# A change to a kernel

A Trainium2 kernel in raw Bass. Each change is traced through the code before it is run; then its result is given, and at the end why.

## The inputs

The reference program's inputs, by name, type and shape:

~~~text
x: float32 [4, 512, 256]
ctx_1024: float32 [4, 1601, 256]
L0_attn_Wq: float32 [256, 1024]
L0_attn_Wk: float32 [256, 1024]
L0_attn_Wv: float32 [256, 1024]
L0_attn_Wo: float32 [1024, 256]
L0_attn_bo: float32 [256]
L0_attn_rel_pos_bias: float32 [16, 256]
L0_xattn_Wq: float32 [256, 256]
L0_xattn_bq: float32 [256]
L0_xattn_Wkv: float32 [512, 256]
L0_xattn_bkv: float32 [512]
L0_xattn_q_gamma: float32 [16]
L0_xattn_k_gamma: float32 [16]
L0_ffn_classifier_weight: float32 [40, 256]
L0_ffn_e_score_correction_bias: float32 [40]
L0_ffn_gate_up_proj: float32 [40, 256, 256]
L0_ffn_down_proj: float32 [32, 256, 128]
~~~

## The kernel

This version passes the check below. Parts that the changes do not touch are left out, as marked.

~~~python
import math
from collections import namedtuple
from contextlib import ExitStack
import concourse.bass as bass
from concourse import mybir
F32 = mybir.dt.float32
F32R = mybir.dt.float32r
I32 = mybir.dt.int32
ALU = mybir.AluOpType
ACT = mybir.ActivationFunctionType
AX = mybir.AxisListType
P = 128
B, T, D = 4, 512, 256
# ... lines 14 to 21 left out
M_KEYS = 1601
XD = D // H
E_ROUTED, E_ALL, TOP_K, INTER = 32, 40, 6, 128
# ... lines 25 to 44 left out
def rsqrt(dve, chain, out, x, tmp, done=None):
    chain.then_wait(dve.tensor_scalar(out.bitcast(I32), x.bitcast(I32), -0.5, float(RSQRT_MAGIC),
                                      ALU.mult, ALU.add))
    for step in range(3):
# ... lines 49 to 53 left out
        if step == 2 and done is not None:
# ... lines 55 to 57 left out
def layernorm(dve, chain, out, x, tiles, stats, mean_var, var, rstd, tmp, done=None):
# ... lines 59 to 66 left out
    for t in range(tiles):
        last = dve.tensor_scalar(out[:, t, :], x[:, t, :], mean_var[:, t, 0:1], rstd[:, t:t + 1],
                                 ALU.subtract, ALU.mult)
        if done is not None and t % TT == TT - 1:
            last.then_inc(done, 1)
    return last
def self_attention(nc, held, x, wq, wk, wv, wo, bo, bias_rev, ext_scratch, x1, rows, slots):
# ... lines 74 to 76 left out
    SLOTS = 6
# ... lines 78 to 110 left out
    with ExitStack() as ctx:
# ... lines 112 to 132 left out
        probs = sb("probs", [P, SLOTS, T])
# ... lines 134 to 188 left out
        def weights_split(eng, n, lo, end):
            for i, piece in enumerate(LOW_ORDER):
# ... lines 191 to 217 left out
        def run_sync(sp, first_loads):
            sp.dma_start(xn[:], x[0].rearrange("(t p) d -> p t d", p=P)).then_inc(xn_in, 16)
            sp.dma_start(ext[:, P:P + BIAS_LEN], bias_rev).then_inc(bias_in, 16)
            for n, (r, w) in enumerate(zip(raw, (wq, wk, wv))):
# ... lines 222 to 268 left out
        def run_gpsimd(pool):
# ... lines 270 to 276 left out
            for s in range(STEPS * B):
                b, i = divmod(s, STEPS)
                for t in (2 * s, 2 * s + 1):
# ... lines 280 to 282 left out
                    pool.tensor_scalar(probs[:, t % SLOTS, 0:w], probs[:, t % SLOTS, 0:w],
# ... lines 284 to 288 left out
        def run_tensor(pe):
# ... lines 290 to 297 left out
            def fill(this):
# ... lines 299 to 307 left out
                elif kind in ("q", "k"):
                    which = "qk".index(kind)
# ... lines 310 to 341 left out
            def products(s):
# ... lines 343 to 345 left out
                for n, (u, v) in enumerate(((q_hi, k_hi), (q_hi, k_lo), (q_lo, k_hi))):
# ... lines 347 to 352 left out
            def turn(t):
# ... lines 354 to 357 left out
                for k in range(r + 1):
                    last = pe.transpose(ptr[t % 2][:, k * P:(k + 1) * P],
                                        probs[:, t % SLOTS, k * P:(k + 1) * P], ident[:])
# ... lines 361 to 377 left out
            for s in range(FIRST, LAST):
# ... lines 379 to 385 left out
                if value_step(s) is not None:
                    times_v(value_step(s))
        def run_scalar(act):
# ... lines 389 to 406 left out
            def exps(t):
# ... lines 408 to 410 left out
                act.activation(probs[:, t % SLOTS, 0:w], probs[:, t % SLOTS, 0:w], ACT.Exp,
# ... lines 412 to 437 left out
        def run_vector(dve, first_halves, first_norm):
# ... lines 439 to 459 left out
            def biased(t):
# ... lines 461 to 464 left out
                if t >= SLOTS:
                    dve.wait_ge(pt_psum, t - SLOTS + 1)
                dve.wait_ge(s_psum, t + 3 if r == 0 else t + 1)
                dve.tensor_tensor_reduce(out=probs[:, t % SLOTS, 0:w], in0=scores_at(t),
# ... lines 469 to 491 left out
                    newton()
                elif n <= 2 * TT + 3:
                    t = n - TT - 4
                    last = dve.tensor_scalar(xn[:, t, :], xn[:, t, :], mean_var[:, t, 0:1],
                                             rstd[:, t:t + 1], ALU.subtract, ALU.mult)
                    if t == TT - 1:
                        last.then_inc(xn_ready, 1)
            dve.memset(ext[:, 0:P], MASKED).then_inc(ext_done, 1)
            dve.wait_ge(bias_in, 16)
            dve.tensor_copy(ext[:, P + BIAS_LEN:],
                            ext[:, P + BIAS_LEN - 1:P + BIAS_LEN].to_broadcast([H, BIAS_LEN])
                            ).then_inc(ext_done, 1)
            for n in range(2 * TT + 4):
                norm_x(0, n)
            def weight_low(piece):
                n, lo, end = W_PIECES[piece]
                dve.wait_ge(w_hi_done, piece + 1)
                dve.tensor_tensor(w_lo[n][:, :, lo:end], raw[n][:, :, lo:end],
                                  w_hi[n][:, :, lo:end].bitcast(F32), ALU.subtract).then_inc(w_ready, 1)
            weight_low(0)
            for this in fills_of(FIRST):
                low(this)
            weight_low(1)
            weight_low(4)
            for s in range(FIRST + 1, LAST):
                if s in (-2, -1):
                    weight_low(s + 4)
                b, i = divmod(s, STEPS)
                if 0 <= s < STEPS * B:
                    biased(2 * s)
                    biased(2 * s + 1)
                if s in (0, 1, 2):
                    weight_low(s + 5)
                if 0 <= s - LAG_T < STEPS * B:
                    t = 2 * (s - LAG_T)
                    h, r, w = tile_of(t)
                    dve.wait_ge(pt_psum, t + 1)
                    if t // (2 * TT) >= 2:
                        dve.wait_ge(o_psum, t // (2 * TT) - 1)
                    dve.tensor_copy(pt_blocks(h, r), turned(t)).then_inc(pt_even, 1)
                if 0 <= s < STEPS * B:
                    dve.wait_ge(exp_ready, 2 * s + 2)
                    dve.reciprocal(recip[:, 2 * i:2 * i + 2], sums[:, 2 * i:2 * i + 2]
                                   ).then_inc(recip_ready, 1)
                for this in fills_of(s):
                    low(this)
                if value_step(s) is not None:
                    pair = value_step(s)
                    if pair >= OUTS:
                        dve.wait_ge(fill_psum, fill_at["y", (pair - OUTS) // PAIRS, TT - 1] + 1)
                    dve.wait_ge(o_psum, pair + 1)
                    dve.tensor_copy(ot[:, pair % OUTS, :], po[:]).then_inc(ot_ready, 1)
                if s == HALVES_AT:
                    first_halves(dve)
                if s == NORM_AT:
                    first_norm(dve)
                if 0 <= b < B - 1 and 0 <= i - NORM_X_AT < 2 * TT + 4:
                    norm_x(b + 1, i - NORM_X_AT)
        def weights_used(eng):
            eng.wait_ge(fill_psum, fill_at["k", B - 1, PAIRS - 1] + 1)
        def finished(eng):
            eng.wait_ge(fill_psum, len(what))
            eng.wait_ge(fill_out, dve_out[-1])
            eng.wait_ge(x1_out, 16 * B)
            eng.wait_ge(filled, 16 * (STEPS * B + 1 + TOP_K * TILES // 2))
        def psum_left(eng):
            eng.wait_ge(fill_out, dve_out[-1])
        return Programs(run_sync, run_gpsimd, run_tensor, run_scalar, run_vector), weights_used, finished, psum_left
def cross_attention(nc, held, finished, psum_left, x1, ctx_t, wq_t, bq, wkv_t, bkv, q_gamma, k_gamma, x2, cls_t, score_bias, rows,
                    picked, sent):
    SAFE = 40.0
    ROWS = 2 * XD
    QUADS = H // 4
    KT = -(-M_KEYS // P)
    GROUPS = [(0, 4), (4, 8), (8, 12), (12, KT)]
    KB_OF = [0, 1, 0, 2]
    SLOTS = QUADS * KT
    LAG_PV = 2
    RING = 6
    TURNED = 3
# ... lines 572 to 583 stand in the diff
             ("qt", 2), ("qt", 3), ("kt", 5)]
    BRANCH_AT = 20
    BEHIND_AT = 0
    BEHIND = [("kt", 6), ("kt", 7), ("kt", 8), ("kt", 9), ("kt", 10), ("kt", 11), ("kt", 12), ("qt", 4), ("qt", 5), ("qt", 6), ("qt", 7)]
    BEHIND_END = BEHIND_AT + len(BEHIND)
# ... lines 589 to 602 stand in the diff
    ROUTE_NORM_AT = {(B - 2, 38): 0, (B - 1, 1): 1, (B - 1, 17): 2}
    ROUTE_EXP_AT = {(B - 2, 48): 0, (B - 1, 12): 1, (B - 1, 28): 2}
    ROUTE_STORE_AT = {(B - 1, 5): 0, (B - 1, 20): 1, (B - 1, 36): 2}
    SEND_FROM = 2
    SEND_LAG = 3
    SENDS_IN_16 = 24
    WEIGHTS_AT = (B - 1, 21)
    MORE_CONSTS_AT = (B - 2, 44)
    HUGE = 3.0e38
    FAR = 1.0e6
    def rows_of(c):
        return min(P, M_KEYS - c * P)
    def quad(j):
        b, r = divmod(j, SLOTS)
# ... lines 617 to 628 stand in the diff
    for s, step in enumerate(FIRST):
# ... lines 630 to 638 stand in the diff
                steps[b, s] = ("o", (b * SLOTS + s) // KT - 1, None)
    steps.update(ROUTE)
    def step_of(b, s):
        return steps.get((b, s))
    loads, x_loads, cuts, squares_q, cuts_q = {}, {}, {}, {}, {}
    lows_q = {}
    rms_parts, norms_k, splits, q_parts, q_norms, q_gains, x_norms = {}, {}, {}, {}, {}, {}, {}
    def put(table, b, s, what):
        table.setdefault((b, s), []).append(what)
    for s, g in ((5, 4), (8, 5), (12, 6)):
        put(loads, -1, s, (0, g))
    for s, g in ((1, 2), (6, 3), (10, 4), (13, 5), (18, 6)):
        put(cuts, -1, s, (0, g))
    for g, at in enumerate(((3, 4, 5), (16, 18, 19), (22, 23, 24))):
        for part, s in enumerate(at):
            put(rms_parts, -1, s, (0, g, part))
    for part in range(3):
        put(rms_parts, 0, part, (0, 3, part))
        put(q_parts, -1, 11 + part, (0, part))
    put(squares_q, -1, 9, 0)
    put(q_norms, -1, 15, 0)
    put(q_gains, -1, 15, 0)
    put(cuts_q, -1, 16, (0, 0))
    put(lows_q, -1, 17, (0, 0))
    put(cuts_q, 0, 5, (0, 1))
    for c in range(KT):
        put(norms_k, -1 if c < 8 else 0, c + 8 if c < 8 else c - 8, (0, c))
        put(splits, -1 if c < 8 else 0, c + 8 if c < 8 else c - 8, (0, c))
    put(loads, -1, 18, (1, 0))
    put(loads, -1, 22, (1, 1))
    put(x_loads, -1, 24, 1)
    put(loads, 0, 7, (1, 2))
    put(loads, 0, 8, (1, 3))
    put(cuts, 0, 6, (1, 0))
# ... lines 673 to 707 stand in the diff
            return kind in ("kt", "qt", "x", "kv")
        return kind in ("kt", "qt") and batch > 0 and (b, s) not in CHANGES
    fill_at, bank_at, left_by, holder = {}, {}, {}, {}
    act_out, dve_out, prepared, before, fill_no = {}, {}, {}, {}, {}
    first_held = {}
    n_act = n_dve = 0
    for b in range(-1, B + 1):
        if b == 0:
            first_held = dict(holder)
        for s in slots_of(b):
            group = (b * SLOTS + s - LAG_PV) // KT if b >= 0 else -1
            if b >= 0 and group >= 0 and (b * SLOTS + s - LAG_PV) % KT == 0:
                left_by[group] = holder.get(6 + group % 2)
            if step_of(b, s) is None:
                continue
            kind, i, batch = step_of(b, s)
            f = len(fill_at)
            bank = PRO_BANKS[f % 8] if b < 0 else 7 - group % 2
            fill_at[b, s], bank_at[f], before[f] = f, bank, holder.get(bank)
            holder[bank] = f
            if by_scalar(b, s):
                n_act += 1
            else:
                n_dve += 1
            act_out[f], dve_out[f] = n_act, n_dve
            if kind in ("kv", "kt", "x", "q", "qt"):
                prepared[batch], fill_no[batch, kind, i] = f, f
    def fill_of(batch, kind, i):
        return fill_no[batch, kind, i]
    with ExitStack() as ctx:
        def sb(name, shape, dt=F32):
            return ctx.enter_context(nc.sbuf_tensor("xa_" + name, shape, dt))
        def sem(name):
            return held.enter_context(nc.semaphore("xa_" + name))
        maxima = sb("maxima", [P, H, TT, 2])
        wkv_hi = sb("wkv_hi", [P, KD, 2 * D], F32R)
        wkv_lo = sb("wkv_lo", [P, KD, 2 * D], F32R)
        x_sb = sb("x", [P, TT, D])
        raw = [sb(f"raw{i}", [P, KD, 2 * P]) for i in range(2)]
        ct_hi = [sb(f"ct_hi{i}", [P, KD, 2 * P], F32R) for i in range(2)]
        ct_lo = [sb(f"ct_lo{i}", [P, KD, 2 * P], F32R) for i in range(2)]
        xn = sb("xn", [P, TT, D])
        wq_sb = sb("wq", [P, KD, D])
        bq_row = sb("bq", [P, D])
        bkv_row = sb("bkv", [P, 2 * D])
        gammas = sb("gammas", [P, 2, XD])
        gain = sb("gain", [P, XD])
        bound = sb("bound", [P, 1])
        unsafe = sb("unsafe", [P, 1], I32)
        ident = sb("ident", [P, P])
        ones = sb("ones", [P, P], F32R)
        stats = sb("stats", [P, TT, 6])
        mean_var = sb("mean_var", [P, TT, 2])
        var = sb("var", [P, TT])
        rstd = sb("rstd", [P, TT])
        tmp = sb("tmp", [P, TT])
        xt = sb("xt", [P, KD, T])
        place_i = sb("place_i", [P, ROUTED * TT, TOP_K], I32)
        k_area = sb("k_area", [P, 14, D])
        qb = sb("qb", [P, 2, TT, D // 2])
        q_lo = sb("q_lo", [P, TT, D], F32R)
        k_aug, v_one = [None, None], [None, None]
        v_one[0] = sb("v_one0", [P, KT, H, XD + 1])
        k_tok = [sb(f"k_tok{i}", [P, H, ROWS], F32R) for i in range(TURNED)]
        kb = [k_area[:, 0:4, :], k_area[:, 4:8, :], k_area[:, 8:9, :]]
        sq = k_area[:, 9:14, :]
        k_aug[0] = sb("k_aug0", [P, QUADS, M_KEYS + 1], F32R)
        k_aug[1] = sb("k_aug1", [P, QUADS, M_KEYS + 1], F32R)
        q_aug = [sb(f"q_aug{i}", [P, Q_RING, T], F32R) for i in range(2)]
        v_one[1] = sb("v_one1", [P, KT, H, XD + 1])
        probs = sb("probs", [P, RING, 2, T])
        q_shift = sb("q_shift", [P, QUADS, T], F32R)
        o_sb = sb("o", [P, T])
        o_norm = sb("o_norm", [P, TT, 4, XD])
        rec = sb("rec", [P, TT, 4])
        square_sum = [sb(f"square_sum{i}", [P, 4 * H]) for i in range(2)]
        rms = [sb(f"rms{i}", [P, 4 * H]) for i in range(4)]
        rms_q = sb("rms_q", [P, TT * H])
        rms_tmp = [sb(f"rms_tmp{i}", [P, 4 * H]) for i in range(2)]
        q_hi = xt[:].rearrange("p c t -> p (c t)").rearrange("p (t d) -> p t d", t=TT).bitcast(F32R)
# ... lines 788 to 804 left out
        at = ROUTED * TT * ROW
# ... lines 806 to 867 left out
        def sq_at(c):
            return 4 if c == KT - 1 else c % 4
# ... lines 870 to 895 left out
        def run_sync(sp, first_weights):
# ... lines 897 to 900 left out
            for b in range(-1, B + 1):
                for s in slots_of(b):
                    if 1 <= b < B and s == STORE_AT:
# ... lines 904 to 908 left out
                    for batch, g in loads.get((b, s), ()):
                        load(sp, batch, g)
                    for batch in x_loads.get((b, s), ()):
# ... lines 912 to 927 left out
                    if (b, s) == WEIGHTS_AT:
                        sp.wait_ge(pv_done, (B - 1) * SLOTS)
# ... lines 930 to 934 left out
        def run_gpsimd(pool, more_consts):
            chain = Chain(pool, pool_chain)
            def cut(batch, g):
# ... lines 938 to 940 left out
                pool.wait_ge(prep_psum, fill_of(before_b, "kv", min(2 * before_g + 1, KT - 1)) + 1)
# ... lines 942 to 945 left out
            def square_k(batch, c):
                m, g, i = rows_of(c), c // 4, c % 4
                pool.wait_ge(k_out, batch * KT + c + 1)
                if i == 0 and c < KT - 1 and batch * 4 + g >= 1:
# ... lines 950 to 952 left out
            def norm_k(batch, c):
# ... lines 954 to 956 left out
                pool.tensor_tensor(heads, heads, rms[g][0:m, i * H:(i + 1) * H].unsqueeze(2)
                                   .to_broadcast([m, H, XD]), ALU.mult).then_inc(kn_ready, 1)
                pool.wait_ge(kn_ready, batch * KT + c + 1)
            def split_k(batch, c):
                m, g, i = rows_of(c), c // 4, c % 4
                slot = (batch * KT + c) % TURNED
                if c >= TURNED:
                    pool.wait_ge(prep_psum, fill_of(batch, "kt", c - TURNED) + 1)
                elif batch >= 1:
                    pool.wait_ge(prep_psum, fill_of(batch - 1, "kt", KT + c - TURNED) + 1)
                heads = kb[KB_OF[g]][0:m, i, :].rearrange("p (h d) -> p h d", h=H)
                chain.then_wait(pool.tensor_copy(k_tok[slot][0:m, :, 0:XD], heads))
                pool.tensor_tensor(k_tok[slot][0:m, :, XD:ROWS], heads,
                                   k_tok[slot][0:m, :, 0:XD].bitcast(F32), ALU.subtract
                                   ).then_inc(k_tok_ready, 1)
            def cut_q(batch, half):
                if half == 0:
                    pool.wait_ge(q_ready, batch + 1)
                else:
                    pool.wait_ge(prep_psum, fill_of(batch, "qt", 3) + 1)
                n = TT * H // 2
                twice = (q_heads[:, half * n:(half + 1) * n, :].unsqueeze(2)
                         .to_broadcast([P, n, 2, XD]))
                hi, lo = (q.rearrange("p t (h a d) -> p (t h) a d", a=2, d=XD)
                          for q in (q_hi, q_lo[:]))
                chain.then_wait(pool.tensor_copy(hi, twice))
                pool.tensor_tensor(lo, twice, hi.bitcast(F32), ALU.subtract
                                   ).then_inc(q_tok_ready, 1)
            def numbered(dst, pattern, base, channel):
                n = math.prod(count for _, count in pattern)
                chain.then_wait(pool.iota(numbers[:, 0:n], pattern=pattern, base=base,
                                          channel_multiplier=channel))
                made = numbers[:, 0:n]
                if len(pattern) == 2:
                    made = made.rearrange("p (a b) -> p a b", b=pattern[1][1])
                chain.then_wait(pool.tensor_copy(dst, made))
            def route_consts():
                pool.wait_ge(prep_psum, fill_of(B - 1, "kt", KT - 1) + 1)
                chain.then_wait(pool.memset(ones_f, 1.0))
                chain.then_wait(pool.tensor_copy(ones_r, ones_f))
                chain.then_wait(pool.affine_select(out=earlier_f, in_=ones_f, compare_op=ALU.is_gt, fill=0.0,
                                                   base=0, pattern=[[1, P]], channel_multiplier=-1))
                chain.then_wait(pool.tensor_copy(earlier_r, earlier_f))
                chain.then_wait(pool.memset(region_at[:, E_ROUTED:], FAR))
                numbered(region_at[:, 0:E_ROUTED], [[REGION, E_ROUTED]], 1, 0)
                numbered(trash_at, [[P * TOP_K, ROUTED * TT], [P, TOP_K]], TRASH, 1)
                numbered(meta[:, :, 2, :], [[1, ROUTED * TT], [B * T, TOP_K]], SLOT_ROWS, TILES)
                pool.nop().then_inc(route_const, 1)
            def send(n):
                t, k = divmod(n, TOP_K)
                if n % (TT * TOP_K) == 0:
                    pool.wait_ge(row_ready, t // TT + 1)
                pool.indirect_dma_start(
                    out=rows, out_offset=bass.IndirectOffsetOnAxis(ap=place_i[:, t, k:k + 1], axis=0),
                    in_=packed[:, t, :], in_offset=None).then_inc(sent[0], 16)
            pool.wait_ge(wkv_in, 16)
            chain.then_wait(pool.memset(ident[:], 0.0))
            chain.then_wait(pool.memset(xt[:, 0, 0:P], 0.0))
            pool.affine_select(out=ident[:], in_=ident[:], compare_op=ALU.not_equal, fill=1.0,
                               base=0, pattern=[[-1, P]], channel_multiplier=1
                               ).then_inc(const_ready, 1)
            pool.wait_ge(const_ready, 1)
            for j in range(4):
                chain.then_wait(pool.memset(xt[ROWS * j:ROWS * j + 1, 0, 0:P], 1.0))
            pool.tensor_copy(ones[:], xt[:, 0, 0:P]).then_inc(const_ready, 1)
            finished(pool)
            for v in v_one:
                last = pool.memset(v[:, :, :, XD:XD + 1], 1.0)
            last.then_inc(const_ready, 1)
            sends = 0
            for b in range(-1, B + 1):
                for s in slots_of(b):
                    step = step_of(b, s)
                    if step is not None and step[0] == "o":
                        g = step[1]
                        if g == QUADS * B - 1:
                            continue
                        if g % QUADS == 0:
                            pool.wait_ge(x_bv_ready, g // QUADS + 1)
                        wait_out(pool, fill_at[b, s])
# ... lines 1037 to 1043 stand in the diff
                                           ALU.add).then_inc(x_bv_ready, 1)
                    if (b, s) == ROUTE_CONSTS_AT:
                        route_consts()
                    if (b, s) == MORE_CONSTS_AT:
                        more_consts(pool)
                    if b == B - 1 and s >= SEND_FROM:
                        pool.wait_ge(pv_done, b * SLOTS + s - SEND_LAG + 1)
                        while sends < min((s - SEND_FROM + 1) * SENDS_IN_16 // 16, ROUTED * TT * TOP_K):
                            send(sends)
                            sends += 1
                    if b >= 0 and step is not None and step[0] == "kv":
                        square_k(step[2], step[1])
                    for batch, c in norms_k.get((b, s), ()):
                        norm_k(batch, c)
                    for batch, c in splits.get((b, s), ()):
                        split_k(batch, c)
                    if b < 0:
                        continue
                    for batch, g in cuts.get((b, s), ()):
                        cut(batch, g)
                    for batch in squares_q.get((b, s), ()):
                        wait_out(pool, fill_of(batch, "q", 1))
                        pool.tensor_tensor(xn[:].rearrange("p t (h d) -> p (t h) d", d=XD),
                                           q_heads, q_heads, ALU.mult).then_inc(q_sq_ready, 1)
                    for batch, half in cuts_q.get((b, s), ()):
                        cut_q(batch, half)
            while sends < ROUTED * TT * TOP_K:
                send(sends)
                sends += 1
        def run_tensor(pe):
            def keys_values(batch, c, bank):
                m, count, i = rows_of(c), CUTS * batch + c // 2, c % 2
                pe.wait_ge(ct_ready, count + 1)
                n = 0
                for k in range(KD):
                    for u, w in ((ct_hi, wkv_hi), (ct_hi, wkv_lo), (ct_lo, wkv_hi)):
                        last = pe.matmul(banks[0:m, bank, :], u[count % 2][:, k, i * P:i * P + m],
                                         w[:, k, :], start=(n == 0), stop=(n == 3 * KD - 1))
                        n += 1
                return last
            def turn_k(batch, c, bank):
                m = rows_of(c)
                pe.wait_ge(k_tok_ready, batch * KT + c + 1)
                for g in range(QUADS):
                    last = pe.transpose(banks[:, bank, g * P:g * P + m],
                                        k_tok[(batch * KT + c) % TURNED][0:m, 4 * g:4 * g + 4, :]
                                        .bitcast(F32).rearrange("p h d -> p (h d)"),
                                        ident[0:m, 0:m])
                return last
            def turn_x(batch, c, bank):
                pe.wait_ge(xn_ready, batch + 1)
                for t in range(TT):
                    last = pe.transpose(banks[:, bank, t * P:(t + 1) * P],
                                        xn[:, t, c * P:(c + 1) * P], ident[:])
                return last
            def project_q(batch, half, bank):
                wait_out(pe, fill_of(batch, "x", 1))
                if batch == 0:
                    pe.wait_ge(w_in, 80)
                for i in range(2):
                    t = 2 * half + i
                    for c in range(KD):
                        last = pe.matmul(banks[:, bank, i * D:(i + 1) * D],
                                         xt[:, c, t * P:(t + 1) * P], wq_sb[:, c, :],
                                         start=(c == 0), stop=(c == KD - 1))
                return last
            def turn_q(batch, n, bank):
                half, g, part = n // 4, n // 2 % 2, (q_hi, q_lo)[n % 2]
                pe.wait_ge(q_tok_ready, 2 * batch + half + 1)
                for t in range(TT):
                    last = pe.transpose(banks[:, bank, t * P:(t + 1) * P],
                                        part[:, t, g * P:(g + 1) * P].bitcast(F32), ident[:])
                return last
            def turn_heads(group, bank):
                for t in range(TT):
                    last = pe.transpose(banks[:, bank, t * P:(t + 1) * P],
                                        o_sb[:, t * P:(t + 1) * P], ident[:])
                return last
            def turn_row(r, c, bank):
                pe.wait_ge(xr_ready, r + 1)
# ... lines 1124 to 1127 left out
            def classify(r, bank):
                wait_out(pe, fill_at[next(at for at, step in ROUTE.items() if step == ("rx", r, 1))])
# ... lines 1130 to 1143 left out
            def prepare(b, s):
                step = step_of(b, s)
                if step is None:
                    return
                kind, i, batch = step
                f = fill_at[b, s]
                if before[f] is not None:
                    wait_out(pe, before[f])
                group = (b * SLOTS + s - LAG_PV) // KT
                if b >= 0 and group >= 1:
                    pe.wait_ge(o_ready, group)
                if kind == "kv":
                    last = keys_values(batch, i, bank_at[f])
                elif kind == "kt":
# ... lines 1158 to 1162 left out
                elif kind == "qt":
                    last = turn_q(batch, i, bank_at[f])
                elif kind == "rx":
                    last = turn_row(i, batch, bank_at[f])
                elif kind == "rl":
                    last = classify(i, bank_at[f])
                elif kind == "rk":
# ... lines 1170 to 1173 left out
            def scores(j, shifted):
# ... lines 1175 to 1178 left out
                if b == 0 and g == 0:
                    wait_out(pe, fill_of(b, "kt", c))
                elif j % SLOTS == 0:
                    wait_out(pe, fill_of(b, "kt", KT - 1))
                if c == 0 and (b == 0 or g == 2):
                    wait_out(pe, fill_of(b, "qt", 2 * g + 1))
# ... lines 1185 to 1189 left out
                for k, q in enumerate(parts):
# ... lines 1191 to 1198 left out
            def times_v(j):
                b, g, c, m = quad(j)
                group = j // KT
                pe.wait_ge(probs_ready, 2 * j + 2)
                if c == 0:
                    if group >= 2:
                        pe.wait_ge(o_ready, group - 1)
                    if left_by[group] is not None:
                        wait_out(pe, left_by[group])
                for i in range(4):
                    last = pe.matmul(banks[32 * i:32 * i + XD + 1, 6 + group % 2, :],
                                     v_one[b % 2][0:m, c, 4 * g + i, :],
                                     probs[0:m, (2 * j + i // 2) % RING, i % 2, :],
                                     start=(c == 0), stop=(c == KT - 1))
                last.then_inc(pv_done, 1)
            def largest(b):
                if b >= 1:
                    pe.wait_ge(probs_ready, 2 * SLOTS * b)
# ... lines 1217 to 1240 left out
            def run(b, shifted):
                for s in slots_of(b):
                    j = b * SLOTS + s
                    if 0 <= b < B:
                        scores(j, shifted)
                    if b >= 0 and 0 <= j - LAG_PV < B * SLOTS:
# ... lines 1247 to 1272 left out
        def run_scalar(act):
# ... lines 1274 to 1279 left out
            def evacuate(b, s):
                step = step_of(b, s)
                if step is None or not by_scalar(b, s):
                    return
                kind, i, nb = step
                f = fill_at[b, s]
                act.wait_ge(prep_psum, f + 1)
                if kind == "kv":
# ... lines 1288 to 1293 left out
                if kind == "kt":
                    m = rows_of(i)
                    act.activation(k_aug[nb % 2][:, :, i * P:i * P + m],
# ... lines 1297 to 1301 left out
                else:
                    act.activation(q_aug[i % 2][:, (4 * nb + i // 2) % Q_RING, :],
                                   banks[:, bank_at[f], :], ACT.Copy).then_inc(prep_out_act, 1)
            def high_first(s):
                step = step_of(-1, s)
                for _, half in cuts_q.get((-1, s), ()):
# ... lines 1308 to 1312 left out
                if step[0] == "kv":
                    c = step[1]
# ... lines 1315 to 1320 left out
                for _, g in cuts.get((-1, s), ()):
                    n = cut_size(g)
                    act.wait_ge(ctx_in[g % 2], 16 * (g // 2 + 1))
                    act.wait_ge(prep_psum, fill_of(0, "kv", 2 * g - 3) + 1)
                    act.activation(ct_hi[g % 2][:, :, 0:n], raw[g % 2][:, :, 0:n], ACT.Copy
                                   ).then_inc(ct0_hi_done, 1)
                if (-1, s) in squares_q:
# ... lines 1328 to 1330 left out
            for b in range(-1, B):
                for s in slots_of(b):
                    if b < 0 and step_of(b, s) is not None and step_of(b, s)[0] == "kv":
# ... lines 1334 to 1336 left out
                    for n in range(2 * (b * SLOTS + s), 2 * (b * SLOTS + s) + 2) if b >= 0 else ():
# ... lines 1338 to 1344 left out
                    if not (b < 0 and step_of(b, s) is not None and step_of(b, s)[0] == "kv"):
# ... lines 1346 to 1369 left out
        def run_vector(dve):
            chain = Chain(dve, dve_chain)
            def newton(out, x, tmp, done=None):
# ... lines 1373 to 1377 left out
                if done is not None:
# ... lines 1379 to 1381 left out
            def rms_part(part, squares, total, out, tmp, done, summed=None):
                if part == 0:
                    last = dve.tensor_reduce(total, squares, AX.X, ALU.add)
                    if summed is None:
# ... lines 1386 to 1391 left out
                elif part == 1:
# ... lines 1393 to 1398 left out
            def rms_k(batch, g, part):
                lo, hi = GROUPS[g]
                m, n = rows_of(lo), (hi - lo) * H
                if part == 0:
                    dve.wait_ge(sq_ready, batch * KT + hi)
                if part == 1 and batch >= 1:
                    dve.wait_ge(k_tok_ready, (batch - 1) * KT + hi)
                rms_part(part, sq[0:m, sq_at(lo):sq_at(lo) + hi - lo, :].rearrange("p t (h d) -> p (t h) d", h=H),
# ... lines 1407 to 1479 left out
            def evacuate(b, s):
                step = step_of(b, s)
                if step is None or step[0] != "kv" and by_scalar(b, s):
                    return
                kind, i, nb = step
                f = fill_at[b, s]
                bank = bank_at[f]
                if kind == "rx":
                    dve.wait_ge(prep_psum, f + 1)
                    dve.tensor_copy(xt[:, nb, :], banks[:, bank, :]).then_inc(prep_out, 1)
                    return
                if kind == "rl":
# ... lines 1492 to 1494 left out
                if kind == "rk":
# ... lines 1496 to 1498 left out
                if kind == "kv":
                    m, g = rows_of(i), i // 4
                    if i % 4 == 0 and g == 2:
                        dve.wait_ge(k_tok_ready, nb * KT + GROUPS[0][1])
                    elif i % 4 == 0 and nb >= 1:
                        dve.wait_ge(k_tok_ready, (nb - 1) * KT + GROUPS[g + 2 if g == 0 else g][1])
# ... lines 1505 to 1509 left out
                    dve.tensor_copy(v_one[nb % 2][0:m, i, :, 0:XD],
# ... lines 1511 to 1514 left out
                if kind == "kt":
                    m = rows_of(i)
                    dve.tensor_copy(k_aug[nb % 2][:, :, i * P:i * P + m],
# ... lines 1518 to 1527 left out
                elif kind == "qt":
                    dve.tensor_copy(q_aug[i % 2][:, (4 * nb + i // 2) % Q_RING, :], banks[:, bank, :]
# ... lines 1530 to 1545 left out
            def normalise_x(batch, part):
                if part == 0:
# ... lines 1548 to 1551 left out
                elif part == 1:
# ... lines 1553 to 1559 left out
                elif part == 2:
                    newton(rstd[:], var[:], tmp[:])
                    newton(rstd[:], var[:], tmp[:])
                else:
                    for t in range(2 * (part - 3), 2 * (part - 2)):
                        last = dve.tensor_scalar(xn[:, t, :], xn[:, t, :], mean_var[:, t, 0:1], rstd[:, t:t + 1],
                                                 ALU.subtract, ALU.mult)
                    if part == 4:
# ... lines 1568 to 1585 left out
            def low_first(s):
                for _, g in cuts.get((-1, s), ()):
# ... lines 1588 to 1607 left out
            for b in range(-1, B + 1):
                if 1 <= b < B:
                    shift_if(b)
                for s in slots_of(b):
# ... lines 1612 to 1614 left out
                    j = b * SLOTS + s - LAG_PV
                    if b >= 0 and j >= 0 and j % KT == KT - 1:
                        group = j // KT
# ... lines 1618 to 1624 left out
                    for batch, g, part in rms_parts.get((b, s), ()):
                        rms_k(batch, g, part)
                    for batch, part in q_parts.get((b, s), ()):
                        if part == 0:
                            dve.wait_ge(q_sq_ready, batch + 1)
                        rms_part(part, xn[:].rearrange("p t (h d) -> p (t h) d", h=H),
                                 square_sum[1][:], rms_q[:], rms_tmp[1][:], None)
                    if (b, s) in q_norms:
# ... lines 1633 to 1635 left out
                    if (b, s) in q_gains:
# ... lines 1637 to 1639 left out
                    for batch, part in x_norms.get((b, s), ()):
                        normalise_x(batch, part)
# ... lines 1642 to 1651 left out
def experts(nc, held, kept, sent, x2, gate_up_p, down_p, rows, slots, picked, out):
# ... lines 1653 to 1682 left out
    with ExitStack() as ctx:
        def sb(name, shape, dt=F32):
            return ctx.enter_context(nc.sbuf_tensor("mo_" + name, shape, dt))
        def skip(name, n=None):
            sb("skip_" + name, [P, (SKIPS[name] if n is None else n) // 4])
# ... lines 1688 to 1733 left out
        steps = sb("steps", [P, E_ROUTED])
# ... lines 1735 to 1826 left out
        def pick(b, k):
            if b * TOP_K + k in APART:
                return apart[APART.index(b * TOP_K + k)][:]
# ... lines 1830 to 1845 left out
        def run_sync(sp):
# ... lines 1847 to 1882 left out
            for n, c in enumerate(by_vector):
# ... lines 1884 to 1982 left out
        def run_tensor(pe):
# ... lines 1984 to 2067 left out
            for n, c in enumerate(BY_TENSOR):
# ... lines 2069 to 2078 left out
        def run_scalar(act):
# ... lines 2080 to 2124 left out
            for n, c in enumerate(BY_TENSOR):
# ... lines 2126 to 2130 left out
        def run_vector(dve):
# ... lines 2132 to 2194 left out
            dve.scalar_tensor_tensor(out=steps[:], in0=n_tiles, scalar=late_rows[:], in1=early_steps[:],
# ... lines 2196 to 2199 left out
            chain.then_wait(dve.tensor_tensor(below[:, 0, :], below[:, 1, :], steps[:], ALU.mult))
# ... lines 2201 to 2271 left out
            for b in range(B):
                chunks = [c for c in range(b * TT // CHUNK, (b + 1) * TT // CHUNK) if c not in BY_TENSOR]
                if not chunks:
                    continue
# ... lines 2276 to 2370 left out
~~~

## The check

Each version is built for the chip and then run in the instruction-level simulator with its race detector on. The run must end, and the outputs must be finite and agree with the reference within bounds. A version can fail by a data race, a semaphore race, a deadlock, NaN or inf, wrong values, a read of memory that it has not written, or a refusal by the build. The simulator fills memory that was never written with NaN and refuses most reads of bytes that still belong to an earlier tile.

## Change 1, to the kernel above

~~~diff
--- before.py
+++ after.py
@@ -572,12 +572,18 @@
     Q_RING = 6
     SPAN = 402
     SPAN_AT = [0, 400, 800, M_KEYS - SPAN]
-    PLAN = [("kv", 0), ("kv", 1), ("kv", 2), ("kv", 3), ("o", 0), ("x", 0), ("x", 1), ("kv", 4),
+    PACKED = [("kv", 0), ("kv", 1), ("kv", 2), ("kv", 3), ("o", 0), ("x", 0), ("x", 1), ("kv", 4),
             ("q", 0), ("q", 1), ("kv", 5), None, ("kv", 6), ("kt", 0), ("kt", 1), ("kv", 7),
             ("kt", 2), ("o", 0), ("kv", 8), ("kt", 3), ("kv", 9), ("kv", 10), ("kv", 11), ("kv", 12),
             ("qt", 0), ("qt", 1), ("qt", 2), ("qt", 3), ("kt", 4), ("kt", 5), ("o", 0), ("kt", 6),
             ("kt", 7), ("kt", 8), ("kt", 9), ("kt", 10), ("kt", 11), ("kt", 12), ("qt", 4), ("qt", 5),
-            ("qt", 6), ("qt", 7), None, ("o", 0), None, None, None, None, None, None, None, None]
+            ("qt", 6), ("qt", 7)]
+    PLAN = [("kv", 0), None, ("kv", 1), ("kv", 2), ("o", 0), ("kv", 3), ("x", 0), ("x", 1),
+            ("kv", 4), ("q", 0), ("q", 1), ("kv", 5), ("kv", 6), ("kt", 0), None, ("kt", 1),
+            ("kv", 7), ("o", 0), ("kt", 2), ("kt", 3), ("kv", 8), ("kv", 9), ("kv", 10), ("kv", 11),
+            ("kv", 12), ("qt", 0), ("qt", 1), None, ("qt", 2), ("qt", 3), ("o", 0), ("kt", 4),
+            ("kt", 5), ("kt", 6), ("kt", 7), ("kt", 8), ("kt", 9), ("kt", 10), ("kt", 11), ("kt", 12),
+            None, ("qt", 4), None, ("o", 0), None, None, ("qt", 5), ("qt", 6), ("qt", 7), None, None, None]
     FIRST = [("kv", 0), ("kv", 1), ("kv", 2), ("kv", 3), ("x", 0), ("x", 1), ("kv", 4), ("kv", 5),
              ("q", 0), ("q", 1), ("kv", 6), ("kv", 7), ("kt", 0), ("kt", 1), ("kt", 2), ("kt", 3),
              ("kv", 8), ("kv", 9), ("kv", 10), ("kv", 11), ("qt", 0), ("qt", 1), ("kv", 12), ("kt", 4),
@@ -589,14 +595,15 @@
     O_AT = 4
     O_SLOTS = [O_AT + KT * i for i in range(QUADS)]
     CUTS = -(-KT // 2)
-    CHANGES = [(0, 27), (0, 40), (1, 27), (1, 40), (2, 27)]
+    CHANGES = [(0, 27), (0, 40)]
     STORE_AT = 6
+    X_BIAS_AT = [6, 14, 14, 14]
     PRO_BANKS = [3, 4, 5, 6, 7, 0, 1, 2]
     ROUTED = B - 1
     ROUTE = {(B - 2, 42): ("rx", 0, 0), (B - 2, 44): ("rx", 0, 1), (B - 2, 45): ("rl", 0, 0),
              (B - 2, 51): ("rk", 0, 0), (B - 1, 6): ("rx", 1, 0), (B - 1, 7): ("rx", 1, 1),
-             (B - 1, 10): ("rl", 1, 0), (B - 1, 19): ("rk", 1, 0), (B - 1, 22): ("rx", 2, 0),
-             (B - 1, 23): ("rx", 2, 1), (B - 1, 26): ("rl", 2, 0), (B - 1, 32): ("rk", 2, 0)}
+             (B - 1, 10): ("rl", 1, 0), (B - 1, 19): ("rk", 1, 0), (B - 1, 24): ("rx", 2, 0),
+             (B - 1, 25): ("rx", 2, 1), (B - 1, 26): ("rl", 2, 0), (B - 1, 32): ("rk", 2, 0)}
     ROUTE_CONSTS_AT = (B - 2, 36)
     ROUTE_LOADS_AT = (B - 2, 30)
     ROUTE_LOAD_AT = {(B - 2, 30): 0, (B - 2, 32): 1, (B - 1, 16): 2}
@@ -617,12 +624,10 @@
         return b, r // KT, r % KT, rows_of(r % KT)
     def slots_of(b):
         return range(O_AT + 1 if b == B else len(FIRST) if b < 0 else SLOTS)
-    real = [s for s in range(SLOTS) if PLAN[s] is not None and PLAN[s][0] != "o"]
+    real = [s for s, step in enumerate(PACKED) if step is not None and step[0] != "o"]
     behind_slots = [s for s in range(BEHIND_END, SLOTS) if s not in O_SLOTS]
     moved = dict(zip(real, behind_slots))
-    def slot_in(b, s):
-        if b != 0:
-            return s
+    def slot_in_first(s):
         later = [moved[r] for r in real if r >= s]
         return later[0] if later else SLOTS - 1
     steps = {}
@@ -630,9 +635,12 @@
         steps[-1, s] = step + (0,)
     for n, step in enumerate(BEHIND):
         steps[0, BEHIND_AT + n] = step + (0,)
-    for b in range(B - 1):
-        for s in real:
-            steps[b, moved[s] if b == 0 else s] = PLAN[s] + (b + 1,)
+    for s in real:
+        steps[0, moved[s]] = PACKED[s] + (1,)
+    for b in range(1, B - 1):
+        for s, step in enumerate(PLAN):
+            if step is not None and step[0] != "o":
+                steps[b, s] = step + (b + 1,)
     for b in range(B + 1):
         for s in O_SLOTS:
             if s in slots_of(b) and b * SLOTS + s > KT:
@@ -673,35 +681,54 @@
     put(cuts, 0, 7, (1, 1))
     for part in range(5):
         put(x_norms, 0, 9 + part, (1, part))
-    for b in range(B - 1):
+    for s, g in ((5, 4), (7, 5), (13, 6)):
+        put(loads, 0, slot_in_first(s), (1, g))
+    for s, g in ((4, 2), (6, 3), (12, 4), (17, 5), (21, 6)):
+        put(cuts, 0, slot_in_first(s), (1, g))
+    for g, at in enumerate((4, 16, 23, 26)):
+        for part in range(3):
+            put(rms_parts, 0, slot_in_first(at) + part, (1, g, part))
+    for c, s in enumerate((7, 8, 9, 10, 19, 20, 21, 22, 26, 27, 28, 29, 30)):
+        put(norms_k, 0, slot_in_first(s), (1, c))
+        put(splits, 0, slot_in_first(PACKED.index(("kt", c)) - 3), (1, c))
+    put(squares_q, 0, slot_in_first(10), 1)
+    for s, g in ((18, 0), (22, 1), (32, 2), (34, 3)):
+        put(loads, 0, slot_in_first(s), (2, g))
+    put(x_loads, 0, slot_in_first(15), 2)
+    for s, g in ((31, 0), (33, 1)):
+        put(cuts, 0, slot_in_first(s), (2, g))
+    for part in range(5):
+        put(x_norms, 0, 47 + part, (2, part))
+    put(cuts_q, 0, slot_in_first(29), (1, 1))
+    for b in range(1, B - 1):
         nb = b + 1
         for s, g in ((5, 4), (7, 5), (13, 6)):
-            put(loads, b, slot_in(b, s), (nb, g))
-        for s, g in ((4, 2), (6, 3), (12, 4), (17, 5), (21, 6)):
-            put(cuts, b, slot_in(b, s), (nb, g))
-        for g, at in enumerate((4, 16, 23, 26)):
+            put(loads, b, s, (nb, g))
+        for s, g in ((4, 2), (6, 3), (12, 4), (17, 5), (22, 6)):
+            put(cuts, b, s, (nb, g))
+        for g, at in enumerate((6, 18, 24, 28)):
             for part in range(3):
-                put(rms_parts, b, slot_in(b, at) + part, (nb, g, part))
-        for c, s in enumerate((7, 8, 9, 10, 19, 20, 21, 22, 26, 27, 28, 29, 30)):
-            put(norms_k, b, slot_in(b, s), (nb, c))
-        for c in range(KT):
-            put(splits, b, slot_in(b, PLAN.index(("kt", c)) - 3), (nb, c))
-        put(squares_q, b, slot_in(b, 10), nb)
-        q_at = (22, 23, 24, 24, 25, 26) if b == 0 else (12, 14, 15, 16, 17, 19)
+                put(rms_parts, b, at + part, (nb, g, part))
+        for c, s in enumerate((9, 10, 11, 12, 21, 22, 23, 24, 26, 27, 28, 29, 30)):
+            put(norms_k, b, s, (nb, c))
+            put(splits, b, PLAN.index(("kt", c)) - 3, (nb, c))
+        put(squares_q, b, 10, nb)
+        put(cuts_q, b, 37, (nb, 1))
+        if nb + 1 < B:
+            for s, g in ((18, 0), (23, 1), (32, 2), (34, 3)):
+                put(loads, b, s, (nb + 1, g))
+            put(x_loads, b, 18, nb + 1)
+            for s, g in ((31, 0), (33, 1)):
+                put(cuts, b, s, (nb + 1, g))
+            for part in range(5):
+                put(x_norms, b, 44, (nb + 1, part))
+    for b in range(B - 1):
+        at = (22, 23, 24, 26, 28, 29) if b == 0 else (11, 12, 14, 15, 17, 19)
         for part in range(3):
-            put(q_parts, b, q_at[part], (nb, part))
-        put(q_norms, b, q_at[3], nb)
-        put(q_gains, b, q_at[4], nb)
-        put(cuts_q, b, q_at[5], (nb, 0))
-        put(cuts_q, b, slot_in(b, 29), (nb, 1))
-        if nb + 1 < B:
-            for s, g in ((18, 0), (22, 1), (32, 2), (34, 3)):
-                put(loads, b, slot_in(b, s), (nb + 1, g))
-            put(x_loads, b, slot_in(b, 15), nb + 1)
-            for s, g in ((31, 0), (33, 1)):
-                put(cuts, b, slot_in(b, s), (nb + 1, g))
-            for part in range(5):
-                put(x_norms, b, 47 + part if b == 0 else 44, (nb + 1, part))
+            put(q_parts, b, at[part], (b + 1, part))
+        put(q_norms, b, at[3], b + 1)
+        put(q_gains, b, at[4], b + 1)
+        put(cuts_q, b, at[5], (b + 1, 0))
     def by_scalar(b, s):
         kind, _, batch = step_of(b, s)
         if b < 0:
@@ -1037,7 +1064,7 @@
                         cols = x_sb[:, :, (g % QUADS) * 4 * XD:(g % QUADS + 1) * 4 * XD]
                         pool.tensor_tensor(cols, cols, o_norm[:].rearrange("p t j d -> p t (j d)"),
                                            ALU.add).then_inc(x2_part, 1)
-                    if 0 <= b < B and s == STORE_AT:
+                    if 0 <= b < B and s == X_BIAS_AT[b]:
                         pool.wait_ge(x_in, 16 * (b + 1))
                         pool.tensor_tensor(x_sb[:], x_sb[:],
                                            bkv_row[:, D:2 * D].unsqueeze(1).to_broadcast([P, TT, D]),
~~~

### Trace

1. The hunks, in order.
 - PACKED keeps the first 42 entries of the old list. PLAN becomes a new 52-entry list for later batches, with fills in banks 6 and 7.
 - CHANGES loses (1,27), (1,40), (2,27). X_BIAS_AT is new. ROUTE moves ("rx",2,*) to slots 24 and 25.
 - `real`, `slot_in_first` and `steps` use PACKED for b = 0 and PLAN for b = 1, 2.
 - The loads, cuts, rms_parts, norms_k, splits and q tables are rewritten. They touch raw, ct_hi/lo, kb, sq, rms, xn, xt (as q_hi) and q_lo.
 - The Pool bias add into x_sb moves from STORE_AT to X_BIAS_AT[b].

2. Sizes. 4 heads x ROWS = 128 gives ROWS 32, XD 16, H 16, QUADS 4. KT = 13, SLOTS = 52, O_SLOTS = 4, 17, 30, 43. The new PLAN reads: kv0 0, kv1 2, kv2 3, kv3 5, x 6 and 7, kv4 8, q 9 and 10, kv5 11, kv6 12, kt0 13, kt1 15, kv7 16, kt2 18, kt3 19, kv8 to kv12 20 to 24, qt0/1 25 and 26, qt2/3 28 and 29, kt4 to kt12 31 to 39, qt4 41, qt5/6/7 46, 47, 48. That is 52 entries with "o" on the O_SLOTS.

3. Batch 0. `real` has 38 entries (42 less three "o" and one None). `behind_slots` is 11..51 less 17, 30, 43, also 38, so every entry is moved: 0 to 11, 24 to 34, 27 to 37, 41 to 51. The only shifts are q_norms to 26, q_gains to 28 and cuts_q half 0 to 29. Batch 1's qt0 sits at 34, so the cut at 29 precedes it. Closed.

4. Can the cuts of b = 1, 2 lock up? `cut` waits for the kv pair two cuts earlier. Cut 2 at 4 needs kv1 (2), cut 3 at 6 needs kv3 (5), cut 4 at 12 needs kv5 (11), cut 5 at 17 needs kv7 (16), cut 6 at 22 needs kv9 (21). Their users come later: kv4 at 8, kv6 at 12, kv8 at 20, kv10 at 22, kv12 at 24. Loads at 5, 7, 13, 18, 23 follow cuts at 4, 6, 12, 17, 22. No cycle.

5. Is the rms chain in order? `dve.wait_ge(sq_ready, batch * KT + hi)` at 6, 18, 24, 28 needs squares of kv3 (5), kv7 (16), kv11 (23), kv12 (24). Norms at 9, 21, 26, 30 start no earlier than part 2 at 8, 20, 26, 30. Splits at 10, 12, 15, 16, 28..36 follow their norms (9..12, 21..24, 26..30). `dve.wait_ge(k_tok_ready, nb * KT + GROUPS[0][1])` at kv8, slot 20, needs the split of tile 3 at Pool slot 16. Split 7 at 31 waits for kt4 at 31, whose own split was at 28; split 12 at 36 waits for kt9 at 36. TensorE needs splits three slots later, so the chain advances.

6. Query path, b = 1, 2. Squares at 10 follow q1; parts at 11, 12, 14, norm 15, gain 17, cut half 0 at 19, qt0 at 25. Half 1 at 37 waits for `fill_of(batch, "qt", 3)` at 29, and qt4 follows at 41. The x load at 18 has its wait in left-out lines; in program slots it falls after the last q part at 14.

7. Bias add. For b = 1, 2, 3 it runs at 14. The first "o" of batch b (g = 4b) is at slot 17: (52b + 17) // 13 - 1 = 4b. So `pool.wait_ge(x_bv_ready, g // QUADS + 1)` comes after the increment on Pool, and the old batch's last part is added at slot 4, before the bias. Closed.

8. ROUTE against the new PLAN. At b = 2 it places ("rx",0,0) at 42, ("rx",0,1) at 44, ("rl",0,0) at 45, ("rk",0,0) at 51. PLAN has None at all four, so `steps.update(ROUTE)` drops no step. At b = 3 slots 24, 25, 26 have no PLAN step, and classify at 26 waits for rx at 25. No step is lost, but which memory do these steps use?

9. The rx evacuation is `dve.tensor_copy(xt[:, nb, :], banks[:, bank, :])`. Its only wait in the printed branch is `dve.wait_ge(prep_psum, f + 1)`. For ("rx",0,0) and ("rx",0,1) nb is 0 and 1, so together they overwrite all of xt, shape [P, KD = 2, T = 512].

10. Who else lives there? `q_hi = xt[:].rearrange("p c t -> p (c t)").rearrange("p (t d) -> p t d", t=TT).bitcast(F32R)`: the same 1024 elements per partition. `cut_q(3, 1)` at (2, 37) fills it with the high parts of heads 8 to 15. `turn_q` chooses `half, g, part = n // 4, n // 2 % 2, (q_hi, q_lo)[n % 2]`. So qt4 reads q_hi at g = 0, qt5 q_lo, qt6 q_hi at g = 1, qt7 q_lo.

11. At b = 2 by hand. qt4 at 41 reads q_hi intact. rx at 42 overwrites xt[:, 0, :], that is q_hi token tiles 0 and 1; rx at 44 overwrites tiles 2 and 3. qt6 at 47 then reads `q_hi[:, t, 128:256]` for t = 0..3, all of it routing rows. In the old PLAN qt7 was at 41, so every query turn of batch 3 came before rx at 42. The new list moves qt5, qt6, qt7 past it. At b = 1 there is no rx, so batch 2 is unharmed; batch 1 comes from PACKED, also unharmed.

12. Does anything refill q_hi between 44 and 47? cuts_q for batch 3 are only at 19 and 37. The wait of qt6 is `q_tok_ready, 2 * batch + half + 1` = 8, already met by the cut at 37. No line restores the data.

13. Race, or ordered wrong data? TensorE issues classify at 45, and classify begins with `wait_out(pe, fill_at[next(... ("rx", r, 1))])`, which names the rx fill at (2, 44). So TensorE stands behind the vector copy of rx1 and, as dve_out counts in order, rx0. qt6 at 47 comes later in TensorE's stream. The Trainium skill page on TensorE states that matmuls start and complete in program order, and qt4's read precedes the rx fill whose prep_psum the vector copy awaits. Both overwrites are therefore ordered with respect to qt4 and qt6. The read is of written bytes, finite and belonging to the same tensor.

14. Consequence. `q_aug[i % 2][:, (4 * nb + i // 2) % Q_RING, :]` for i = 6, nb = 3 receives routing rows as the high part of quad 3, while qt7 supplies the proper low part. The scores of heads 12 to 15 in batch 3 are then products of keys with unrelated rows. The routing rows follow a ROUTE_NORM step, so values of ordinary size are expected, which leaves the exponentials finite. The softmax weights over 1601 keys are wrong, so the batch 3 rows in `x_sb` and the output differ.

15. Remaining places. q_aug ring: qt6 for batch b + 1 lands in the ring slot of quad 1 of batch b, last used by slot 25, so slot 47 is safe. qt7 at 48 precedes the next batch's quad 3 at slot 39; the printed wait covers qt5 at g = 2, and kv0 at the next slot 0 for b = 1 takes the bank whose holder was qt7, which forces its evacuation. Scalar's part under the shorter CHANGES lies in left-out lines.

16. Weighing. Every new wait traced has its producer earlier, so no deadlock is expected. The fault of steps 9 to 14 holds on every schedule: routing data overwrites the query high parts before qt6 reads them, with ordering supplied by classify. The forecast is finite but wrong values in batch 3.

Verdict before the run: it gives wrong values (chance of passing: 5 in 100).

### Result

The version deadlocked.

~~~text
DeadlockException: Deadlock detected!
simulate(): machine quiescent with 64 timeline(s) still parked — deadlock:
  core 0 I-19859: parked on SemWait { wait: SyncWait { sync_type: semaphore, id: 167, ant_name: Some("xa_k_tok_ready"), wait_mode: sem_ge_imm, wait_value: Some(52), wait_reg: None }, receive_overhead_ns: 29 }
  core 0 I-27332: parked on SemWait { wait: SyncWait { sync_type: semaphore, id: 158, ant_name: Some("xa_prep_psum"), wait_mode: sem_ge_imm, wait_value: Some(158), w
~~~

## Trying a fix

`xa_k_tok_ready` at 52 is 3 * 13 + 12 + 1, the wait of `turn_k` for tile 12 of batch 3. The second line is cut, but counting fills makes kt12 at (2, 39) number 157, so `xa_prep_psum` at 158 fits `route_consts`, which awaits that fill. The GpSimd stream calls it at (2, 36), before `split_k` of tile 12 in the same slot, while TensorE needs that split. The new PLAN moved kt12 from 37 to 39 and its split from 34 to 36. Step 9's `xt` fault also stands behind it. A repair must put the split before the constants and every batch 3 query turn that reads `q_hi` before rx. Filling slot 27 ends the turns at 42, before the "o" at 43; rx then moves to 44. The constants go to 38, still behind the cut at 37, as the passing order had it.

~~~diff
--- before.py
+++ after.py
@@ -582,7 +582,7 @@
             ("kv", 4), ("q", 0), ("q", 1), ("kv", 5), ("kv", 6), ("kt", 0), None, ("kt", 1),
             ("kv", 7), ("o", 0), ("kt", 2), ("kt", 3), ("kv", 8), ("kv", 9), ("kv", 10), ("kv", 11),
-            ("kv", 12), ("qt", 0), ("qt", 1), None, ("qt", 2), ("qt", 3), ("o", 0), ("kt", 4),
-            ("kt", 5), ("kt", 6), ("kt", 7), ("kt", 8), ("kt", 9), ("kt", 10), ("kt", 11), ("kt", 12),
-            None, ("qt", 4), None, ("o", 0), None, None, ("qt", 5), ("qt", 6), ("qt", 7), None, None, None]
+            ("kv", 12), ("qt", 0), ("qt", 1), ("qt", 2), ("qt", 3), ("kt", 4), ("o", 0), ("kt", 5),
+            ("kt", 6), ("kt", 7), ("kt", 8), ("kt", 9), ("kt", 10), ("kt", 11), ("kt", 12), ("qt", 4),
+            ("qt", 5), ("qt", 6), ("qt", 7), ("o", 0), None, None, None, None, None, None, None, None]
     FIRST = [("kv", 0), ("kv", 1), ("kv", 2), ("kv", 3), ("x", 0), ("x", 1), ("kv", 4), ("kv", 5),
              ("q", 0), ("q", 1), ("kv", 6), ("kv", 7), ("kt", 0), ("kt", 1), ("kt", 2), ("kt", 3),
@@ -601,9 +601,9 @@
     PRO_BANKS = [3, 4, 5, 6, 7, 0, 1, 2]
     ROUTED = B - 1
-    ROUTE = {(B - 2, 42): ("rx", 0, 0), (B - 2, 44): ("rx", 0, 1), (B - 2, 45): ("rl", 0, 0),
+    ROUTE = {(B - 2, 44): ("rx", 0, 0), (B - 2, 45): ("rx", 0, 1), (B - 2, 46): ("rl", 0, 0),
              (B - 2, 51): ("rk", 0, 0), (B - 1, 6): ("rx", 1, 0), (B - 1, 7): ("rx", 1, 1),
              (B - 1, 10): ("rl", 1, 0), (B - 1, 19): ("rk", 1, 0), (B - 1, 24): ("rx", 2, 0),
              (B - 1, 25): ("rx", 2, 1), (B - 1, 26): ("rl", 2, 0), (B - 1, 32): ("rk", 2, 0)}
-    ROUTE_CONSTS_AT = (B - 2, 36)
+    ROUTE_CONSTS_AT = (B - 2, 38)
     ROUTE_LOADS_AT = (B - 2, 30)
     ROUTE_LOAD_AT = {(B - 2, 30): 0, (B - 2, 32): 1, (B - 1, 16): 2}
~~~

Tile 12 is split at 35, kt12 turns at 38, and the constants wait there with nothing owed. Query turns take 39 to 42, rx 44 and 45, classify 46, two slots before the exponentials at 48. Splits 4 to 12 move to 26 and 28 to 35, each behind its norm, and PLAN still has 52 entries. The risk is a left-out wait or overlay tied to the old places, such as routing loads or norms beside the query cut at 37. Chance of passing: 69 in 100.

The patched version passed the check.

The run confirms that the patched version, not run on a chip, clears the deadlock. It cures the cause: the last split at 35 precedes the constants, wherever 36 or 38 puts them, so that move was not tested alone. Nor was the new order of query turns and rx. Given up are the gaps at 27, 40 and 42 (rx stood at 42 at b = 2) and the late turns at 46 to 48, at b = 1 too, where no ROUTE step stands.

## Why change 1 failed

A wait must not stand in one instruction stream ahead of work that its own producer needs. The rule comes from the code: Pool calls `route_consts()` before its loop over `splits`. In the passing kernel the last split came two slots before the constants. The Trainium skill page on hangs lists unsatisfiable waits as a cause, so a chip would hang too (not run).

The trace in hindsight. Step 5 went wrong at "so the chain advances". It had the needed numbers, "split 12 at 36 waits for kt9 at 36", but checked only waits within the key chain. Step 8 took up ROUTE and passed over `ROUTE_CONSTS_AT = (B - 2, 36)`, which is printed as context directly under it. The body of `route_consts` and the Pool loop that calls it are both printed. Listing every Pool action of slot (2, 36) in code order would have shown the cycle. Step 16's "Every new wait traced has its producer earlier" was thus true only of the waits traced; its "no deadlock is expected" was false.

The overwrite of `q_hi` in steps 9 to 14 follows from the printed lines, but TensorE stopped at kt12 in slot 39, before rx at 42, so it was never reached, and the verdict of wrong values named the wrong failure. The patched version does not have it: qt6 stands at 41 and qt7 at 42, before rx at 44.

To carry over. When a change moves steps between numbered slots, list for each engine every action pinned to a fixed slot, such as `ROUTE_CONSTS_AT`, and check that its wait does not need, directly or through another engine, work the same engine issues later, whether further down in the same slot or in a later one.
